# A change to a kernel

A Trainium2 kernel in Tile. Each change is traced through the code before it is run; then its result is given, and at the end why.

## The inputs

From the reference program:

~~~python
kernel_name = 'mk_hybrid_d1_jaxref_r4_7a97df'
~~~

The reference program's inputs, by name, type and shape:

~~~text
L0_attn_a_x: float32 [8, 512, 256]
L0_attn_a_c_attn_w: float32 [768, 256]
L0_attn_a_c_attn_b: float32 [768]
L0_attn_a_q2l_w: float32 [32, 16]
L0_attn_a_q2l_b: float32 [32]
L0_attn_a_kv2l_w: float32 [32, 16]
L0_attn_a_kv2l_b: float32 [32]
L0_attn_a_l2o_w: float32 [16, 32]
L0_attn_a_l2o_b: float32 [16]
L0_attn_a_wqk_w: float32 [32, 32]
L0_attn_a_wqk_b: float32 [32]
L0_attn_a_cproj_w: float32 [256, 256]
L0_attn_a_cproj_b: float32 [256]
L0_attn_b_gamma: float32 [256]
L0_attn_b_beta: float32 [256]
L0_attn_b_in_w: float32 [256, 1024]
L0_attn_b_conv_w: float32 [512, 4]
L0_attn_b_conv_b: float32 [512]
L0_attn_b_xproj_w: float32 [512, 96]
L0_attn_b_dt_w: float32 [64, 512]
L0_attn_b_dt_b: float32 [512]
L0_attn_b_A_log: float32 [512, 16]
L0_attn_b_D_skip: float32 [512]
L0_attn_b_conv_w_b: float32 [512, 4]
L0_attn_b_conv_b_b: float32 [512]
L0_attn_b_xproj_w_b: float32 [512, 96]
L0_attn_b_dt_w_b: float32 [64, 512]
L0_attn_b_dt_b_b: float32 [512]
L0_attn_b_A_log_b: float32 [512, 16]
L0_attn_b_D_skip_b: float32 [512]
L0_attn_b_merge_w: float32 [1024, 512]
L0_attn_b_out_w: float32 [512, 256]
L0_ffn_w_gate: float32 [704, 256]
L0_ffn_w_up: float32 [704, 256]
L0_ffn_w_down: float32 [256, 704]
~~~

## The kernel

This version passes the check below. Parts that the changes do not touch are left out, as marked.

~~~python
from contextlib import ExitStack
import numpy as np
import concourse.bass as bass
import concourse.tile as tile
from concourse import mybir
from concourse._compat import with_exitstack
F32 = mybir.dt.float32
FPR = mybir.dt.float32r
BF16 = mybir.dt.bfloat16
I32 = mybir.dt.int32
AF = mybir.ActivationFunctionType
ALU = mybir.AluOpType
AX = mybir.AxisListType
P = 128
T = 512
C = 256
NT = T // P
NH = 16
HD = 16
LAT = 32
INNER = 512
ND = INNER // P
NS = 16
DTR = 64
FF = 704
HF = FF // 2
NEG = -1.0e30
_PRE = "L0_attn_a_", "L0_attn_b_", "L0_ffn_"
def shape_constants():
# ... lines 30 to 33 left out
    cos = np.tile(cos.T, (4, 1))
    sin = np.tile(sin.T, (4, 1))
# ... lines 36 to 39 left out
    lo = np.where(p[None, :] < p[:, None], NEG, 0.0).astype(np.float32)
# ... lines 41 to 52 left out
def tile_hybrid(ctx: ExitStack, tc: tile.TileContext, w: dict, consts: bass.AP, out: bass.AP):
    nc = tc.nc
    V, S, G, PE = nc.vector, nc.scalar, nc.gpsimd, nc.tensor
    x_in = w["x"]
    B = x_in.shape[0]
    _, offs = shape_constants()
    cp = ctx.enter_context(tc.tile_pool(name="cp", bufs=1))
    wk = ctx.enter_context(tc.tile_pool(name="wk", bufs=2))
    ps = ctx.enter_context(tc.tile_pool(name="ps", bufs=4, space=bass.MemoryType.PSUM))
    dr = ctx.enter_context(tc.tile_pool(name="dr", bufs=2, space=bass.MemoryType.DRAM))
    cnt = [0]
    TB = 5
    TC = 6
    NH4 = 3
    NKS = 1
    def const(shape, dt, tag):
        return cp.tile(shape, dt, tag=tag, name=tag)
    def work(shape, dt, tag, bufs=2):
        cnt[0] += 1
        return wk.tile(shape, dt, tag=tag, name=f"{tag}_{cnt[0]}", bufs=bufs)
    BANKS = {"pa": 2, "pb": 3, "pp": 1, "y0": 1, "y1": 1}
    def psum(tag="pb"):
        cnt[0] += 1
        return ps.tile([P, 512], F32, tag=tag, name=f"{tag}_{cnt[0]}", bufs=BANKS[tag])
    def mm(o, L, R, start=True, stop=True, **kw):
        if isinstance(L, tuple):
            PE.matmul(o, L[0], R[0], start=start, stop=False, **kw)
            PE.matmul(o, L[0], R[1], start=False, stop=False, **kw)
            PE.matmul(o, L[1], R[0], start=False, stop=stop, **kw)
        else:
            PE.matmul(o, L, R, start=start, stop=stop, **kw)
    nkeep = offs["up"][0]
# ... lines 85 to 88 left out
    def cview(n):
        o, k = offs[n]
        return cst[:, o : o + k]
# ... lines 92 to 94 left out
    idb = const([P, P], BF16, "idb")
    upb = const([P, P], BF16, "upb")
# ... lines 97 to 104 left out
    def transpose(o, i, n=None):
        k = i.shape[0]
        PE.transpose(o, i, ident[:k, :k])
    def split_rows(dst, row, n):
        hl = work([1, 2, 512], FPR, "h", NH4)
        S.copy(hl[:, 0, :n], row)
        V.tensor_tensor(hl[:, 1, :n], row, hl[:, 0, :n].bitcast(F32), ALU.subtract)
        nc.sync.dma_start(dst[0:1, :n].bitcast(F32), hl[:, 0, :n].bitcast(F32))
        nc.sync.dma_start(dst[1:2, :n].bitcast(F32), hl[:, 1, :n].bitcast(F32))
    wv = [const([P, 2, 256], FPR, f"wv{i}") for i in range(2)]
    wcp = const([P, 2, 256], F32, "wcp")
    bf2 = const([2, C], FPR, "bf2")
    bcol = const([P, 4, 4], F32, "bcol")
    wqk_d = dr.tile([4, 4, P, 2, 2, P], F32, tag="wqkd", name="wqk_d", bufs=1)
    win_d = dr.tile([8, P, 2, P], F32, tag="wind", name="win_d", bufs=1)
    wqkT = const([P, P], F32, "wqkT")
    wqkb = const([P, 1], F32, "wqkb")
    VW = HD + 1
    vs = const([P, NT, NH * VW + 16], F32, "vs")
    G.memset(vs, 1.0)
    ksts = [const([98, 4, T], FPR, f"kst{i}") for i in range(NKS)]
    for kst in ksts:
        V.tensor_copy(kst[96:98, :, :], ones[96:98, 0:1, None].to_broadcast([2, 4, T]))
    def prep_attention():
        caw = work([P, 6, C], F32, "u", 2)
# ... lines 130 to 146 left out
        nc.sync.dma_start(l2r, w["l2o_w"].rearrange("d l -> l d"), allow_slow_non_contiguous=True)
        k2n = work([LAT, HD], F32, "k2n", 1)
        nc.sync.dma_start(k2n, w["kv2l_w"])
        k2b = work([LAT, 1], F32, "k2b", 1)
        nc.sync.dma_start(k2b, w["kv2l_b"].rearrange("(d o) -> d o", o=1), allow_slow_non_contiguous=True)
        lbc = work([P, 2], F32, "lbc", 1)
        for h in range(4):
            s = slice(h * LAT, (h + 1) * LAT)
            nc.sync.dma_start(lbc[s, 0:1], w["q2l_b"].rearrange("(d o) -> d o", o=1), allow_slow_non_contiguous=True)
            nc.sync.dma_start(lbc[s, 1:2], w["kv2l_b"].rearrange("(d o) -> d o", o=1), allow_slow_non_contiguous=True)
        cpb = work([1, C], F32, "tmp", TB)
        nc.sync.dma_start(cpb, w["cproj_b"].rearrange("(o d) -> o d", o=1))
        isq = float(np.float32(LAT) ** np.float32(-0.5))
        V.tensor_scalar(wqkb, wqkb, isq, None, ALU.mult)
        V.tensor_scalar(wqr, wqr, isq, None, ALU.mult)
        def blockdiag(dst, src, mask, n, k):
            V.tensor_tensor(
                dst.rearrange("p (h k) -> p h k", h=n),
                src[:, None, :].to_broadcast([P, n, k]),
                mask[:, :, None].to_broadcast([P, n, k]),
                ALU.mult,
            )
# ... lines 169 to 175 left out
        V.tensor_copy(k2e.rearrange("p (h k) -> p h k", h=8), k2n[:, None, :].to_broadcast([LAT, 8, HD]))
        V.tensor_copy(l2e.rearrange("p (h k) -> p h k", h=8), l2r[:, None, :].to_broadcast([LAT, 8, HD]))
        pm = psum()
        PE.matmul(pm[:, :HD], k2e, l2r, start=True, stop=True)
        msb = work([P, HD], F32, "msb", 1)
        V.tensor_copy(msb, pm[:, :HD])
        bdm = work([P, P], F32, "hff", 2)
        blockdiag(bdm, msb, m8, 8, HD)
        for half in range(2):
            for q, (bd, base) in enumerate(((bdq, 0), (bdk, 2))):
                st = [work([P, 2, 2, 2, P], FPR, "h", NH4) for _ in range(2)]
                for ct in range(2):
                    o = psum()
                    PE.matmul(o[:, :256], caw[:, base + half, ct * P : (ct + 1) * P], bd, start=True, stop=True)
                    og = o[:, :256].rearrange("p (g l) -> p g l", g=2)
                    oe = og.rearrange("p g (l two) -> p g l two", two=2)
                    wr = work([P, 2, P], F32, "tmp", TB)
                    we = wr.rearrange("p g (l two) -> p g l two", two=2)
                    V.tensor_scalar(we[:, :, :, 0], oe[:, :, :, 1], -1.0, None, ALU.mult)
                    V.tensor_copy(we[:, :, :, 1], oe[:, :, :, 0])
                    for r, src in ((0, og), (1, wr)):
                        S.copy(st[r][:, :, 0, ct, :], src)
                        V.tensor_tensor(st[r][:, :, 1, ct, :], src, st[r][:, :, 0, ct, :].bitcast(F32), ALU.subtract)
                for r in range(2):
                    for g in range(2):
                        nc.sync.dma_start(wqk_d[2 * q + r, half * 2 + g], st[r][:, g].bitcast(F32))
            for ct in range(2):
                o = psum()
                PE.matmul(o[:, :P], caw[:, 4 + half, ct * P : (ct + 1) * P], bdm, start=True, stop=True)
                hs = slice(half * P, (half + 1) * P)
                S.copy(wv[0][:, ct, hs], o[:, :P])
                V.tensor_tensor(wv[1][:, ct, hs], o[:, :P], wv[0][:, ct, hs].bitcast(F32), ALU.subtract)
        for q, (bd, base) in enumerate(((bdq, 0), (bdk, 2))):
            for g in range(4):
                o = psum()
                PE.matmul(o[:, 0:1], bd[:, (g % 2) * P : (g % 2 + 1) * P], cab[:, base + g // 2 : base + g // 2 + 1],
                          start=True, stop=True)
                V.tensor_tensor(bcol[:, 2 * q, g : g + 1], o[:, 0:1], lbc[:, q : q + 1], ALU.add)
            o = psum()
            PE.matmul(o[:, 0:4], rot, bcol[:, 2 * q, :], start=True, stop=True)
            V.tensor_copy(bcol[:, 2 * q + 1, :], o[:, 0:4])
        cpw = work([P, 2, C], F32, "tmp", TB)
        nc.sync.dma_start(cpw, w["cproj_w"].rearrange("(a p) c -> p a c", p=P))
        for ct in range(2):
# ... lines 220 to 228 left out
        for half in range(2):
# ... lines 230 to 233 left out
        for half in range(2):
# ... lines 235 to 237 left out
        split_rows(bf2, row[:, :C], C)
    def newton_rsqrt(dst, v, n, th):
        q = work([P, n], F32, "nrq" + th, 2)
        V.tensor_scalar(dst.bitcast(I32), v.bitcast(I32), -0.5, 1597463007.0, ALU.mult, ALU.add)
        for _ in range(3):
            V.tensor_tensor(q, dst, dst, ALU.mult)
            V.tensor_tensor(q, q, v, ALU.mult)
            V.tensor_scalar(q, q, -0.5, 1.5, ALU.mult, ALU.add)
            V.tensor_tensor(dst, dst, q, ALU.mult)
    def layernorm(dst, src, th=""):
        st = work([P, NT, 6], F32, "lnst" + th, 2)
        mv = work([P, NT, 2], F32, "lnmv" + th, 2)
        for i in range(NT):
            V.bn_stats(st[:, i, :], src[:, i, :])
        for i in range(NT):
            V.bn_aggr(mv[:, i, :], st[:, i, :])
        ve = work([P, NT], F32, "lnve" + th, 2)
        r = work([P, NT], F32, "lnr" + th, 2)
        V.tensor_scalar(ve, mv[:, :, 1], 1e-5, None, ALU.add)
        newton_rsqrt(r, ve, NT, th)
        nm = work([P, NT], F32, "lnnm" + th, 2)
        V.tensor_tensor(nm, mv[:, :, 0], r, ALU.mult)
        V.tensor_scalar(nm, nm, -1.0, None, ALU.mult)
        for i in range(NT):
            S.activation(dst[:, i, :], src[:, i, :], AF.Identity, bias=nm[:, i : i + 1], scale=r[:, i : i + 1])
    def token_transpose(dst, src, lo=None, tag="pb"):
        for ct in range(2):
            o = psum(tag)
            for i in range(NT):
                transpose(o[:, i * P : (i + 1) * P], src[:, i, ct * P : (ct + 1) * P])
            S.copy(dst[:, ct, :], o)
            if lo is not None:
                V.tensor_tensor(lo[:, ct, :], o, dst[:, ct, :].bitcast(F32), ALU.subtract)
    def attention(b, scr):
        xn = work([P, NT, C], F32, "xn", 1)
        nc.sync.dma_start(xn, x_in[b].rearrange("(a p) c -> p a c", p=P))
        layernorm(xn, xn)
        yield
        xT = [work([P, 2, T], FPR, "xT", 1), work([P, 2, T], FPR, "xTl", 1)]
        token_transpose(xT[0], xn, xT[1], "pa")
        for i in range(NT):
            o = psum("pa")
            ti = slice(i * P, (i + 1) * P)
            for ct in range(2):
                mm(o[:, :C], (xT[0][:, ct, ti], xT[1][:, ct, ti]), (wv[0][:, ct, :], wv[1][:, ct, :]), start=(ct == 0), stop=(ct == 1))
            S.copy(vs[:, i, : NH * VW].rearrange("p (h d) -> p h d", h=NH)[:, :, :HD],
                   o[:, :C].rearrange("p (h d) -> p h d", h=NH))
        y = work([P, NT, NH, HD], F32, "xn", 1)
        yield
        for g in range(4):
            yield from attention_group(b, g, xT, y)
        for i in range(NT):
            yf = y[:, i].rearrange("p h d -> p (h d)")
            o = psum("pa")
            for ct in range(2):
                transpose(o[:, ct * P : (ct + 1) * P], yf[:, ct * P : (ct + 1) * P])
            yT = work([P, 2, P], F32, "yT", 2)
            S.copy(yT.rearrange("p a t -> p (a t)"), o[:, :C])
            o = psum("pa")
            for ct in range(2):
                mm(o[:, :C], yT[:, ct, :], wcp[:, ct, :], start=(ct == 0), stop=False)
            PE.matmul(o[:, :C], onesr, bf2[:, :C], start=False, stop=True)
            xr = work([P, C], F32, "yT", 2)
            nc.sync.dma_start(xr, x_in[b, i * P : (i + 1) * P, :])
            V.tensor_tensor(xr, o[:, :C], xr, ALU.add)
            nc.sync.dma_start(scr["x1"][i * P : (i + 1) * P, :], xr)
            yield
    def roped(xT, g, q):
        ts_ = []
        for r, tab in ((0, cos_t), (1, sin_t)):
            wp = work([P, 2, 2, P], FPR, "wp", 2)
            nc.sync.dma_start(wp.bitcast(F32), wqk_d[2 * q + r, g])
            o = psum("pa")
            for ct in range(2):
                mm(o, (wp[:, 0, ct, :], wp[:, 1, ct, :]), (xT[0][:, ct, :], xT[1][:, ct, :]), start=(ct == 0), stop=(ct == 1))
            t = work([P, T], F32, "tmp", TB)
            V.scalar_tensor_tensor(t, o, bcol[:, 2 * q + r, g : g + 1], tab, ALU.add, ALU.mult)
            ts_.append(t)
        G.tensor_tensor(ts_[0], ts_[0], ts_[1], ALU.add)
        return ts_[0]
    def stack(dst, hl, order, g):
        cnt[0] += 1
        d = dr.tile([4, LAT, 2, T], F32, tag="hld", name=f"hld_{cnt[0]}", bufs=4)
        nc.sync.dma_start(d.rearrange("h l a t -> (h l) a t"), hl.bitcast(F32))
        for r, k in enumerate(order):
            nc.sync.dma_start(dst[r * LAT : (r + 1) * LAT, :, :].bitcast(F32), d[:, :, k, :].rearrange("h l t -> l h t"))
    def attention_group(b, g, xT, y):
        k = roped(xT, g, 1)
        kst = ksts[g % NKS]
        qst = work([98, 4, T], FPR, "qst", NKS)
        hl = work([P, 2, T], FPR, "hl", 1)
        S.copy(hl[:, 0, :], k)
        G.tensor_tensor(hl[:, 1, :], k, hl[:, 0, :].bitcast(F32), ALU.subtract)
        stack(kst, hl, (0, 0, 1), g)
        yield
        q = roped(xT, g, 0)
        o = psum("pa")
        PE.matmul(o, wqkT, q, start=True, stop=True)
        hl = work([P, 2, T], FPR, "hl", 1)
        S.activation(hl[:, 0, :], o, AF.Identity, bias=wqkb[:, 0:1])
        V.scalar_tensor_tensor(hl[:, 1, :], o, wqkb[:, 0:1], hl[:, 0, :].bitcast(F32), ALU.add, ALU.subtract)
        stack(qst, hl, (0, 1, 0), g)
        yield
        M = work([P, 4, NT], F32, "mx", 2)
        def scores(o, j, qt):
            n = (qt + 1) * P
            PE.matmul(o[:, :n], qst[:96, j, qt * P : (qt + 1) * P], kst[:96, j, :n], start=True, stop=False)
            PE.matmul(o[:, qt * P : n], idb, upb, start=False, stop=True)
            V.tensor_reduce(M[:, j, qt : qt + 1], o[:, :n], AX.X, ALU.max, negate=True)
        for j in range(4):
            for qt in range(NT - 1, -1, -1):
                scores(psum("pa"), j, qt)
            yield
        o = psum("pa")
        transpose(o[:16, :P], M.rearrange("p a h -> p (a h)"))
        mhl = work([16, 2, P], FPR, "yT", 2)
        S.copy(mhl[:, 0, :], o[:16, :P])
        V.tensor_tensor(mhl[:, 1, :], o[:16, :P], mhl[:, 0, :].bitcast(F32), ALU.subtract)
        cnt[0] += 1
        md = dr.tile([2, 4, NT, P], F32, tag="md", name=f"md_{cnt[0]}", bufs=4)
        nc.sync.dma_start(md.rearrange("a h q p -> (h q) a p"), mhl.bitcast(F32))
        nc.sync.dma_start(qst[96:98, :, :].bitcast(F32), md.rearrange("a h q p -> a h (q p)"))
        yield
        po = psum("pa")
        for kt in range(NT):
            pts = []
            n = (NT - kt) * P
            for j in range(4):
                o = psum("pa")
                PE.matmul(o[:, :n], kst[:, j, kt * P : (kt + 1) * P], qst[:, j, kt * P :], start=True, stop=False)
                PE.matmul(o[:, :P], idb, lob, start=False, stop=True)
                pt = work([P, T], F32, "pt", 4)
                S.activation(pt[:, :n], o[:, :n], AF.Exp)
                pts.append(pt)
            for j in range(4):
                h = g * 4 + j
                PE.matmul(
                    po[j * 32 : (j + 1) * 32, kt * P :], vs[:, kt, h * VW : h * VW + 32], pts[j][:, :n],
                    start=(kt == 0), stop=(kt == NT - 1), tile_position=(0, j * 32),
                )
            yield
        osb = work([P, T], F32, "tmp", TB)
        S.copy(osb, po)
        o = psum("pa")
        for i in range(NT):
            transpose(o[:, i * P : (i + 1) * P], osb[:, i * P : (i + 1) * P])
        o4 = o.rearrange("p (i h d) -> p i h d", i=NT, h=4)
        rd = work([P, NT, 4, 1], F32, "rd", 2)
        V.reciprocal(rd, o4[:, :, :, HD : HD + 1])
        V.tensor_tensor(y[:, :, g * 4 : (g + 1) * 4, :], o4[:, :, :, :HD], rd.to_broadcast([P, NT, 4, HD]), ALU.mult)
    def fp4(dst, src, n, tag, twice=False, pp=P):
        nb = n // 16
        eng = G
        mx = work([P, FF // 16], F32, "qmx", 2)[:pp, :nb]
        s3 = src.rearrange("p (b k) -> p b k", k=16)
        V.tensor_reduce(mx, s3, AX.X, ALU.max, apply_absolute_value=True)
        ns = work([P, FF // 16], F32, "qns", 2)[:pp, :nb]
        V.tensor_scalar(ns, mx, -1.0 / 6.0, -2e-12 if twice else -1e-12, ALU.mult, ALU.min)
        rs = work([P, FF // 16], F32, "qrs", 2)[:pp, :nb]
        V.reciprocal(rs, ns)
        V.tensor_scalar(rs, rs, 1.0 - 2.0**-23, None, ALU.mult)
        v = work([P, FF], F32, "qv", 2)[:pp, :n]
        a = work([P, FF], F32, "qa", 1)[:pp, :n]
        eng.tensor_tensor(v.rearrange("p (b k) -> p b k", k=16), s3, rs[:, :, None].to_broadcast([pp, nb, 16]), ALU.mult)
        V.tensor_scalar(a.bitcast(I32), v.bitcast(I32), 0x7F800000, None, ALU.bitwise_and)
        V.tensor_scalar(a, a, 1.0, 1.5 * 2.0**22, ALU.max, ALU.mult)
        V.tensor_tensor(v, a, v, ALU.add)
        V.tensor_tensor(v, v, a, ALU.subtract)
        eng.tensor_tensor(dst.rearrange("p (b k) -> p b k", k=16), v.rearrange("p (b k) -> p b k", k=16),
                          ns[:, :, None].to_broadcast([pp, nb, 16]), ALU.mult)
    wgu = const([P, 2, 2, FF], F32, "wgu")
    wdn = const([P, 6, C], F32, "wdn")
    def prep_ffn():
        for k, nm in enumerate(("w_gate", "w_up")):
            for hb in range(2):
                st = work([88, 2, 2, C], F32, "h", NH4)
                nc.sync.dma_start(
                    st.rearrange("p a e c -> p (a e) c"),
                    w[nm][hb * HF : (hb + 1) * HF, :].rearrange("(a p) c -> p a c", p=88),
                )
                for a in range(2):
                    sa = st[:, a].rearrange("p e c -> p (e c)")
                    fp4(sa, sa, 2 * C, "qw", pp=88)
                q = st.rearrange("p a e c -> p (a e c)")
                for ct in range(2):
                    o = psum()
                    for a in range(4):
                        transpose(o[:, a * 88 : (a + 1) * 88], q[:, a * C + ct * P : a * C + (ct + 1) * P])
                    S.copy(wgu[:, ct, k, hb * HF : (hb + 1) * HF], o[:, :HF])
        for a in range(2):
            q = work([P, FF], F32, "hff", 2)
            nc.sync.dma_start(q, w["w_down"][a * P : (a + 1) * P, :])
            fp4(q, q, FF, "qw")
            for half in range(2):
                o = psum()
                for k in range(3):
                    kt = half * 3 + k
                    n = min(P, FF - kt * P)
                    transpose(o[:n, k * P : (k + 1) * P], q[:, kt * P : kt * P + n])
                for k in range(3):
                    kt = half * 3 + k
                    n = min(P, FF - kt * P)
                    S.copy(wdn[:n, kt, a * P : (a + 1) * P], o[:n, k * P : (k + 1) * P])
    def ffn(src, dst):
        xn = work([P, NT, C], F32, "fxn", 1)
        nc.sync.dma_start(xn, src.rearrange("(a p) c -> p a c", p=P))
        layernorm(xn, xn, "f")
        yield
        for i in range(0, NT, 2):
            sl = xn[:, i : i + 2, :].rearrange("p a c -> p (a c)")
            fp4(sl, sl, 2 * C, "qx")
            yield
        xT = work([P, 2, T], F32, "fxT", 1)
        token_transpose(xT, xn)
        hs_ = {}
        for i in range(NT + 1):
            if i < NT:
                h = hs_[i] = work([P, FF], F32, "hff", 2)
                ti = slice(i * P, (i + 1) * P)
                for half in range(2):
                    hs = slice(half * HF, (half + 1) * HF)
                    og, ou = psum(), psum()
                    for k, o in ((0, og), (1, ou)):
                        for ct in range(2):
                            mm(o[:, :HF], xT[:, ct, ti], wgu[:, ct, k, hs], start=(ct == 0), stop=(ct == 1))
                    S.activation(h[:, hs], og[:, :HF], AF.Tanh, scale=0.5)
                    V.scalar_tensor_tensor(h[:, hs], h[:, hs], 1.0, og[:, :HF], ALU.add, ALU.mult)
                    V.tensor_tensor(h[:, hs], h[:, hs], ou[:, :HF], ALU.mult)
                    yield
                fp4(h, h, FF, "qh", twice=True)
                yield
            if i == 0:
                continue
            i -= 1
            q = hs_.pop(i)
            hT = work([P, 6, P], F32, "hT", 1)
            for lo_, hi_ in ((0, 4), (4, 6)):
                o = psum()
                for kt in range(lo_, hi_):
                    n = min(P, FF - kt * P)
                    transpose(o[:n, (kt - lo_) * P : (kt - lo_ + 1) * P], q[:, kt * P : kt * P + n])
                if lo_ == 0:
                    S.copy(hT[:, 0:4, :].rearrange("p a t -> p (a t)"), o)
                else:
                    S.copy(hT[:, 4, :], o[:, :P])
                    S.copy(hT[:64, 5, :], o[:64, P : 2 * P])
            xr = work([P, C], F32, "xrf", 2)
            nc.sync.dma_start(xr, src[i * P : (i + 1) * P, :])
            o = psum()
            for kt in range(6):
                n = min(P, FF - kt * P)
                mm(o[:, :C], hT[:n, kt, :], wdn[:n, kt, :], start=(kt == 0), stop=(kt == 5))
            V.scalar_tensor_tensor(xr, o[:, :C], 0.5, xr, ALU.mult, ALU.add)
            nc.sync.dma_start(dst[i * P : (i + 1) * P, :], xr)
            yield
    bin_ = const([P, 8], F32, "bin")
    binh = const([P, 8], F32, "binh")
    wout_d = dr.tile([P, ND, C], F32, tag="woutd", name="wout_d", bufs=1)
    wxp_d = dr.tile([2, P, ND, 96], F32, tag="wxpd", name="wxp_d", bufs=1)
# ... lines 497 to 500 left out
    NA = 2
    TH = T // 2
# ... lines 503 to 509 left out
    G.memset(dbt, 1.0)
    def prep_mamba():
        gb = work([P, 2, 2], F32, "gb", 1)
        nc.sync.dma_start(gb[:, 0, :], w["gamma"].rearrange("(a p) -> p a", p=P), allow_slow_non_contiguous=True)
        nc.sync.dma_start(gb[:, 1, :], w["beta"].rearrange("(a p) -> p a", p=P), allow_slow_non_contiguous=True)
        o = psum()
        win = work([P, 2, 2 * INNER], F32, "dt", 2)
        nc.sync.dma_start(win, w["in_w"].rearrange("(a p) n -> p a n", p=P))
        for m in range(8):
            for ct in range(2):
                PE.matmul(o[:, m : m + 1], win[:, ct, m * P : (m + 1) * P], gb[:, 1, ct : ct + 1],
                          start=(ct == 0), stop=(ct == 1))
        V.tensor_copy(bin_, o[:, :8])
        V.tensor_scalar(binh, bin_, 0.5, None, ALU.mult)
        for ct in range(2):
            V.tensor_scalar(win[:, ct, :], win[:, ct, :], gb[:, 0, ct : ct + 1], None, ALU.mult)
        nc.sync.dma_start(win_d.rearrange("m p a n -> p a m n"), win.rearrange("p a (m n) -> p a m n", m=8))
        wout = work([P, ND, C], F32, "h", NH4)
        nc.sync.dma_start(wout, w["out_w"].rearrange("(a p) n -> p a n", p=P))
        V.tensor_scalar(wout, wout, 0.5, None, ALU.mult)
        nc.sync.dma_start(wout_d, wout)
        for d, sx in enumerate(("", "_b")):
            wxp = work([P, ND, 96], F32, "tmpA", 3)
            nc.sync.dma_start(wxp, w["xproj_w" + sx].rearrange("(a p) n -> p a n", p=P))
            V.tensor_scalar(wxp, wxp, 0.5, None, ALU.mult)
            V.tensor_scalar(wxp[:, :, DTR : DTR + NS], wxp[:, :, DTR : DTR + NS], 0.5, None, ALU.mult)
            nc.sync.dma_start(wxp_d[d], wxp)
            nc.sync.dma_start(Aneg[:, d], w["A_log" + sx].rearrange("(a p) n -> p a n", p=P))
            nc.sync.dma_start(Dh[:, d, :], w["D_skip" + sx].rearrange("(a p) -> p a", p=P), allow_slow_non_contiguous=True)
            nc.sync.dma_start(cw[:, d], w["conv_w" + sx].rearrange("(a p) k -> p a k", p=P))
            nc.sync.dma_start(cb[:, d, :], w["conv_b" + sx].rearrange("(a p) -> p a", p=P), allow_slow_non_contiguous=True)
        S.activation(Aneg, Aneg, AF.Exp)
        V.tensor_scalar(Aneg, Aneg, -1.0, None, ALU.mult)
        V.tensor_scalar(Dh, Dh, 0.5, None, ALU.mult)
    def conv(d, m, xs, dst):
        def tap(k):
            o = k if d == 0 else 6 - k
            return xs[:, o : o + T]
        acc = work([P, T], F32, "tmpB", TC)
        S.activation(acc, tap(3), AF.Identity, bias=cb[:, d, m : m + 1], scale=cw[:, d, m, 3:4])
        for k in range(3):
            V.scalar_tensor_tensor(acc, tap(k), cw[:, d, m, k : k + 1], acc, ALU.mult, ALU.add)
        S.activation(dst, acc, AF.Tanh, scale=0.5)
        V.scalar_tensor_tensor(dst, dst, 1.0, acc, ALU.add, ALU.mult)
    def mamba_pre(src, scr):
        xn = work([P, NT, C], F32, "fxn", 1)
        nc.sync.dma_start(xn, src.rearrange("(a p) c -> p a c", p=P))
        layernorm(xn, xn, "f")
        for i in range(NT):
            xr = work([P, C], F32, "xrf", 2)
            nc.sync.dma_start(xr, src[i * P : (i + 1) * P, :])
            G.tensor_tensor(xr, xr, xn[:, i, :], ALU.add)
            nc.sync.dma_start(scr["x3"][i * P : (i + 1) * P, :], xr)
        yield
        layernorm(xn, xn, "f")
        xT = work([P, 2, T], F32, "fxT", 1)
        token_transpose(xT, xn)
        yield
        for m in range(8):
            wp = work([P, 2, P], F32, "xrf", 2)
            nc.sync.dma_start(wp, win_d[m])
            o = psum()
            for ct in range(2):
                mm(o, wp[:, ct, :], xT[:, ct, :], start=(ct == 0), stop=(ct == 1))
            if m < ND:
                xs = xsb[m % 2]
                S.activation(xs[:, 3 : 3 + T], o, AF.Identity, bias=bin_[:, m : m + 1])
                yield
                for d in range(2):
                    xb = work([P, T], F32, "tmpB", TC)
                    conv(d, m, xs, xb)
                    nc.sync.dma_start(scr["xc"][4 * d + m], xb)
                    yield
            else:
                th = work([P, T], F32, "tmpB", TC)
                S.activation(th, o, AF.Tanh, bias=binh[:, m : m + 1], scale=0.5)
                zb = work([P, T], F32, "tmpB", TC)
                S.activation(zb, o, AF.Identity, bias=bin_[:, m : m + 1])
                V.scalar_tensor_tensor(zb, th, 1.0, zb, ALU.add, ALU.mult)
                nc.sync.dma_start(scr["sz"][m - ND], zb)
                yield
    def merge(scr):
        gt = []
        for mp in range(2):
            mg = [psum() for _ in range(2)]
            for kt in range(8):
                wp = work([P, 2 * P], F32, "tmpB", TC)
                nc.sync.dma_start(wp, w["merge_w"][kt * P : (kt + 1) * P, mp * 2 * P : (mp + 1) * 2 * P])
                yp = work([P, T], F32, "tmpB", TC)
                nc.sync.dma_start(yp, scr["y"][kt])
                for e in range(2):
                    mm(mg[e], wp[:, e * P : (e + 1) * P], yp, start=(kt == 0), stop=(kt == 7))
            for e in range(2):
                sz = work([P, T], F32, "tmpB", TC)
                nc.sync.dma_start(sz, scr["sz"][2 * mp + e])
                V.tensor_tensor(sz, mg[e], sz, ALU.mult)
                gt.append(sz)
            yield
        wout = work([P, ND, C], F32, "fxT", 1)
        nc.sync.dma_start(wout, wout_d)
        for i in range(NT):
            o = psum()
            xr = work([P, C], F32, "xrf", 2)
            nc.sync.dma_start(xr, scr["x3"][i * P : (i + 1) * P, :])
            for kt in range(ND):
                mm(o[:, :C], gt[kt][:, i * P : (i + 1) * P], wout[:, kt, :], start=(kt == 0), stop=(kt == ND - 1))
            V.tensor_tensor(xr, o[:, :C], xr, ALU.add)
            nc.sync.dma_start(scr["x4"][i * P : (i + 1) * P, :], xr)
            yield
    def ssm_prep(b, d, scr):
        u = work([P, ND, T], F32, "u", 2)
        nc.sync.dma_start(u, scr["xc"][4 * d : 4 * d + 4].rearrange("m p t -> p m t"))
        sx = ("", "_b")[d]
        wxp = work([P, ND, 96], F32, "tmpA", 3)
        nc.sync.dma_start(wxp, wxp_d[d])
        wdt = work([DTR + 1, INNER], F32, "tmpA", 3)
        nc.sync.dma_start(wdt[:DTR, :], w["dt_w" + sx])
        nc.sync.dma_start(wdt[DTR : DTR + 1, :], w["dt_b" + sx].rearrange("(o n) -> o n", o=1))
        o = psum("pp")
        for m in range(ND):
            mm(o[:96, :], wxp[:, m, :], u[:, m, :], start=(m == 0), stop=(m == ND - 1))
        S.copy(dbt[:DTR, :], o[:DTR, :])
        bc = work([32, T], F32, "tmpA", 3)
        S.copy(bc, o[DTR:96, :])
        bcd = dr.tile([NS, 2, T], F32, tag="bcd", name=f"bcd_{b}_{d}", bufs=3)
        nc.sync.dma_start(bcd.rearrange("n k t -> k n t"), bc)
        dt = work([P, ND, T], F32, "dt", 2)
        prep[(b, d)] = dt, u, bcd
        for m in range(ND):
            o = psum("pp")
            PE.matmul(o, wdt[:, m * P : (m + 1) * P], dbt, start=True, stop=True)
            ex = work([P, T], F32, "tmpA", 3)
            lg = work([P, T], F32, "tmpA", 3)
            S.activation(dt[:, m, :], o, AF.Relu)
            S.activation(ex, o, AF.Abs)
            S.activation(ex, ex, AF.Exp, scale=-1.0)
            S.activation(lg, ex, AF.Ln, bias=1.0)
            G.tensor_tensor(dt[:, m, :], dt[:, m, :], lg, ALU.add)
            V.tensor_scalar(lg, ex, 1.0, -1.0, ALU.add, ALU.add)
            G.tensor_tensor(ex, ex, lg, ALU.subtract)
            V.tensor_tensor(dt[:, m, :], dt[:, m, :], ex, ALU.add)
            G.tensor_tensor(u[:, m, :], dt[:, m, :], u[:, m, :], ALU.mult)
            yield
    def ssm(b, d, scr):
        dt, u, bcd = prep[(b, d)]
        lo, z = (1, 0) if d == 0 else (0, TH)
# ... lines 656 to 703 left out
    def scratch(b):
        def d(n, shape):
            return dr.tile(shape, F32, tag="s" + n, name=f"s{n}_{b}", bufs=5)
        return {"x1": d("x1", [T, C]), "x2": d("x2", [T, C]), "x3": d("x3", [T, C]), "x4": d("x4", [T, C]),
                "xc": d("xc", [8, P, T]), "sz": d("sz", [4, P, T]), "y": d("y", [8, P, T])}
    def thread_a(b):
        if b < B:
            scrs[b] = scratch(b)
            yield from attention(b, scrs[b])
    def thread_b(done, new):
        if 0 <= done < B:
            yield from merge(scrs[done])
            yield from ffn(scrs[done]["x4"], out[done])
        if new < B:
            if new == 0:
                prep_ffn()
            yield from ffn(scrs[new]["x1"], scrs[new]["x2"])
            if new == 0:
                prep_mamba()
            yield from mamba_pre(scrs[new]["x2"], scrs[new])
    def interleave(*gens):
        runs = []
        for n, g in gens:
            runs.append([0.0, n, g])
        tot = max(n for n, _ in gens)
        for r in range(tot):
            for run in runs:
                run[0] += run[1] / tot
                while run[0] >= 1.0 - 1e-9:
                    run[0] -= 1.0
                    next(run[2], None)
            yield
        for run in runs:
            for _ in run[2]:
                yield
    def thread_s(b):
        for d in range(2):
            nb, nd = (b, 1) if d == 0 else (b + 1, 0)
            nxt = ssm_prep(nb, nd, scrs[nb]) if nb < B else iter(())
            for k, _ in enumerate(ssm(b, d, scrs[b])):
                if k >= PREP_AT and k % 2 == 0:
                    next(nxt, None)
                yield
            for _ in nxt:
                pass
    NA_, NB_, NS_ = 54, 110, 64
    PREP_AT = 14
    prep = {}
    prep_attention()
    scrs = {}
    for _ in thread_a(0):
        pass
    for _ in interleave((NA_, thread_a(1)), (NB_ // 2, thread_b(-1, 0))):
        pass
    for _ in ssm_prep(0, 0, scrs[0]):
        pass
    for _ in interleave((NA_, thread_a(2)), (NB_ // 2, thread_b(-1, 1))):
        pass
    for b in range(B):
        for _ in interleave((NS_, thread_s(b)), (NA_, thread_a(b + 3)), (NB_, thread_b(b - 1, b + 2))):
            pass
    for _ in thread_b(B - 1, B):
        pass
_A = ["x", "c_attn_w", "c_attn_b", "q2l_w", "q2l_b", "kv2l_w", "kv2l_b", "l2o_w", "l2o_b", "wqk_w", "wqk_b", "cproj_w", "cproj_b"]
_M = ["gamma", "beta", "in_w", "conv_w", "conv_b", "xproj_w", "dt_w", "dt_b", "A_log", "D_skip", "conv_w_b", "conv_b_b",
      "xproj_w_b", "dt_w_b", "dt_b_b", "A_log_b", "D_skip_b", "merge_w", "out_w"]
_F = ["w_gate", "w_up", "w_down"]
_INS = [("L0_attn_a_" + n, n) for n in _A] + [("L0_attn_b_" + n, n) for n in _M] + [("L0_ffn_" + n, n) for n in _F]
def kernel(**inputs):
# ... lines 773 to 779 left out
    for full, short in _INS:
        a = _np.ascontiguousarray(inputs[full])
        arrays[f"in_{short}"] = a
        args[short] = nc.dram_tensor(f"in_{short}", a.shape, _mybir.dt.from_np(a.dtype), kind="ExternalInput").ap()
    ct, _ = shape_constants()
    arrays["consts"] = ct
    cst = nc.dram_tensor("consts", ct.shape, _mybir.dt.from_np(ct.dtype), kind="ExternalInput").ap()
    shape = arrays["in_x"].shape
    out = nc.dram_tensor("out_0", shape, _mybir.dt.from_np(_np.dtype("float32")), kind="ExternalOutput").ap()
# ... lines 789 to 793 left out
~~~

## The check

Each version is built for the chip and then run in the instruction-level simulator with its race detector on. The run must end, and the outputs must be finite and agree with the reference within bounds. A version can fail by a data race, a semaphore race, a deadlock, NaN or inf, wrong values, a read of memory that it has not written, or a refusal by the build. The simulator fills memory that was never written with NaN and refuses most reads of bytes that still belong to an earlier tile. Tile gives a tile its slot at its first write; tiles of one tag take their slots in the order in which the code first writes them, while other ready work may be reordered; a deadlock over slots is found when the kernel is built.

## Change 1, to the kernel above

~~~diff
--- before.py
+++ after.py
@@ -1,3 +1,4 @@
+import itertools
 from contextlib import ExitStack
 import numpy as np
 import concourse.bass as bass
@@ -61,8 +62,9 @@
     ps = ctx.enter_context(tc.tile_pool(name="ps", bufs=4, space=bass.MemoryType.PSUM))
     dr = ctx.enter_context(tc.tile_pool(name="dr", bufs=2, space=bass.MemoryType.DRAM))
     cnt = [0]
-    TB = 5
+    TB = 4
     TC = 6
+    XB = 3
     NH4 = 3
     NKS = 1
     def const(shape, dt, tag):
@@ -70,7 +72,7 @@
     def work(shape, dt, tag, bufs=2):
         cnt[0] += 1
         return wk.tile(shape, dt, tag=tag, name=f"{tag}_{cnt[0]}", bufs=bufs)
-    BANKS = {"pa": 2, "pb": 3, "pp": 1, "y0": 1, "y1": 1}
+    BANKS = {"pa": 1, "po": 1, "pb": 3, "pp": 1, "y0": 1, "y1": 1}
     def psum(tag="pb"):
         cnt[0] += 1
         return ps.tile([P, 512], F32, tag=tag, name=f"{tag}_{cnt[0]}", bufs=BANKS[tag])
@@ -111,11 +113,11 @@
         V.tensor_tensor(hl[:, 1, :n], row, hl[:, 0, :n].bitcast(F32), ALU.subtract)
         nc.sync.dma_start(dst[0:1, :n].bitcast(F32), hl[:, 0, :n].bitcast(F32))
         nc.sync.dma_start(dst[1:2, :n].bitcast(F32), hl[:, 1, :n].bitcast(F32))
-    wv = [const([P, 2, 256], FPR, f"wv{i}") for i in range(2)]
+    wv = const([P, 2, 256], F32, "wv")
     wcp = const([P, 2, 256], F32, "wcp")
     bf2 = const([2, C], FPR, "bf2")
     bcol = const([P, 4, 4], F32, "bcol")
-    wqk_d = dr.tile([4, 4, P, 2, 2, P], F32, tag="wqkd", name="wqk_d", bufs=1)
+    wqk_d = dr.tile([2, 4, P, 2, 2, P], F32, tag="wqkd", name="wqk_d", bufs=1)
     win_d = dr.tile([8, P, 2, P], F32, tag="wind", name="win_d", bufs=1)
     wqkT = const([P, P], F32, "wqkT")
     wqkb = const([P, 1], F32, "wqkb")
@@ -154,7 +156,7 @@
             s = slice(h * LAT, (h + 1) * LAT)
             nc.sync.dma_start(lbc[s, 0:1], w["q2l_b"].rearrange("(d o) -> d o", o=1), allow_slow_non_contiguous=True)
             nc.sync.dma_start(lbc[s, 1:2], w["kv2l_b"].rearrange("(d o) -> d o", o=1), allow_slow_non_contiguous=True)
-        cpb = work([1, C], F32, "tmp", TB)
+        cpb = work([1, C], F32, "yT", 2)
         nc.sync.dma_start(cpb, w["cproj_b"].rearrange("(o d) -> o d", o=1))
         isq = float(np.float32(LAT) ** np.float32(-0.5))
         V.tensor_scalar(wqkb, wqkb, isq, None, ALU.mult)
@@ -183,28 +185,22 @@
         blockdiag(bdm, msb, m8, 8, HD)
         for half in range(2):
             for q, (bd, base) in enumerate(((bdq, 0), (bdk, 2))):
-                st = [work([P, 2, 2, 2, P], FPR, "h", NH4) for _ in range(2)]
+                st = work([P, 2, 2, 2, P], F32, "h", NH4)
                 for ct in range(2):
                     o = psum()
                     PE.matmul(o[:, :256], caw[:, base + half, ct * P : (ct + 1) * P], bd, start=True, stop=True)
                     og = o[:, :256].rearrange("p (g l) -> p g l", g=2)
                     oe = og.rearrange("p g (l two) -> p g l two", two=2)
-                    wr = work([P, 2, P], F32, "tmp", TB)
-                    we = wr.rearrange("p g (l two) -> p g l two", two=2)
+                    we = st[:, :, 1, ct, :].rearrange("p g (l two) -> p g l two", two=2)
+                    S.copy(st[:, :, 0, ct, :], og)
                     V.tensor_scalar(we[:, :, :, 0], oe[:, :, :, 1], -1.0, None, ALU.mult)
                     V.tensor_copy(we[:, :, :, 1], oe[:, :, :, 0])
-                    for r, src in ((0, og), (1, wr)):
-                        S.copy(st[r][:, :, 0, ct, :], src)
-                        V.tensor_tensor(st[r][:, :, 1, ct, :], src, st[r][:, :, 0, ct, :].bitcast(F32), ALU.subtract)
-                for r in range(2):
-                    for g in range(2):
-                        nc.sync.dma_start(wqk_d[2 * q + r, half * 2 + g], st[r][:, g].bitcast(F32))
+                for g in range(2):
+                    nc.sync.dma_start(wqk_d[q, half * 2 + g], st[:, g])
             for ct in range(2):
                 o = psum()
                 PE.matmul(o[:, :P], caw[:, 4 + half, ct * P : (ct + 1) * P], bdm, start=True, stop=True)
-                hs = slice(half * P, (half + 1) * P)
-                S.copy(wv[0][:, ct, hs], o[:, :P])
-                V.tensor_tensor(wv[1][:, ct, hs], o[:, :P], wv[0][:, ct, hs].bitcast(F32), ALU.subtract)
+                S.copy(wv[:, ct, half * P : (half + 1) * P], o[:, :P])
         for q, (bd, base) in enumerate(((bdq, 0), (bdk, 2))):
             for g in range(4):
                 o = psum()
@@ -260,32 +256,45 @@
         V.tensor_scalar(nm, nm, -1.0, None, ALU.mult)
         for i in range(NT):
             S.activation(dst[:, i, :], src[:, i, :], AF.Identity, bias=nm[:, i : i + 1], scale=r[:, i : i + 1])
-    def token_transpose(dst, src, lo=None, tag="pb"):
+    def token_transpose(dst, src, tag="pb"):
         for ct in range(2):
             o = psum(tag)
             for i in range(NT):
                 transpose(o[:, i * P : (i + 1) * P], src[:, i, ct * P : (ct + 1) * P])
             S.copy(dst[:, ct, :], o)
-            if lo is not None:
-                V.tensor_tensor(lo[:, ct, :], o, dst[:, ct, :].bitcast(F32), ALU.subtract)
     def attention(b, scr):
         xn = work([P, NT, C], F32, "xn", 1)
         nc.sync.dma_start(xn, x_in[b].rearrange("(a p) c -> p a c", p=P))
         layernorm(xn, xn)
         yield
-        xT = [work([P, 2, T], FPR, "xT", 1), work([P, 2, T], FPR, "xTl", 1)]
-        token_transpose(xT[0], xn, xT[1], "pa")
+        xT = work([P, 2, T], F32, "xT", 1)
+        token_transpose(xT, xn, "pa")
+        yield
+        lat = yield from latents(xT, 0)
         for i in range(NT):
             o = psum("pa")
-            ti = slice(i * P, (i + 1) * P)
             for ct in range(2):
-                mm(o[:, :C], (xT[0][:, ct, ti], xT[1][:, ct, ti]), (wv[0][:, ct, :], wv[1][:, ct, :]), start=(ct == 0), stop=(ct == 1))
+                mm(o[:, :C], xT[:, ct, i * P : (i + 1) * P], wv[:, ct, :], start=(ct == 0), stop=(ct == 1))
             S.copy(vs[:, i, : NH * VW].rearrange("p (h d) -> p h d", h=NH)[:, :, :HD],
                    o[:, :C].rearrange("p (h d) -> p h d", h=NH))
         y = work([P, NT, NH, HD], F32, "xn", 1)
         yield
         for g in range(4):
-            yield from attention_group(b, g, xT, y)
+            ahead = latents(xT, g + 1) if g < 3 else iter(())
+            nxt = None
+            for k, _ in enumerate(heads(g, lat, y)):
+                if k % 2 == 0:
+                    try:
+                        next(ahead)
+                    except StopIteration as e:
+                        nxt = e.value or nxt
+                yield
+            while nxt is None and g < 3:
+                try:
+                    next(ahead)
+                except StopIteration as e:
+                    nxt = e.value
+            lat = nxt
         for i in range(NT):
             yf = y[:, i].rearrange("p h d -> p (h d)")
             o = psum("pa")
@@ -303,50 +312,58 @@
             nc.sync.dma_start(scr["x1"][i * P : (i + 1) * P, :], xr)
             yield
     def roped(xT, g, q):
+        wp = work([P, 2, 2, P], F32, "wp", 2)
+        nc.sync.dma_start(wp, wqk_d[q, g])
         ts_ = []
         for r, tab in ((0, cos_t), (1, sin_t)):
-            wp = work([P, 2, 2, P], FPR, "wp", 2)
-            nc.sync.dma_start(wp.bitcast(F32), wqk_d[2 * q + r, g])
-            o = psum("pa")
+            o = psum("pp")
             for ct in range(2):
-                mm(o, (wp[:, 0, ct, :], wp[:, 1, ct, :]), (xT[0][:, ct, :], xT[1][:, ct, :]), start=(ct == 0), stop=(ct == 1))
+                mm(o, wp[:, r, ct, :], xT[:, ct, :], start=(ct == 0), stop=(ct == 1))
             t = work([P, T], F32, "tmp", TB)
             V.scalar_tensor_tensor(t, o, bcol[:, 2 * q + r, g : g + 1], tab, ALU.add, ALU.mult)
             ts_.append(t)
         G.tensor_tensor(ts_[0], ts_[0], ts_[1], ALU.add)
         return ts_[0]
-    def stack(dst, hl, order, g):
+    def spill(hl):
         cnt[0] += 1
-        d = dr.tile([4, LAT, 2, T], F32, tag="hld", name=f"hld_{cnt[0]}", bufs=4)
+        d = dr.tile([4, LAT, 2, T], F32, tag="hld", name=f"hld_{cnt[0]}", bufs=6)
         nc.sync.dma_start(d.rearrange("h l a t -> (h l) a t"), hl.bitcast(F32))
+        return d
+    def stack(dst, d, order):
         for r, k in enumerate(order):
             nc.sync.dma_start(dst[r * LAT : (r + 1) * LAT, :, :].bitcast(F32), d[:, :, k, :].rearrange("h l t -> l h t"))
-    def attention_group(b, g, xT, y):
+    def latents(xT, g):
         k = roped(xT, g, 1)
-        kst = ksts[g % NKS]
-        qst = work([98, 4, T], FPR, "qst", NKS)
+        yield
         hl = work([P, 2, T], FPR, "hl", 1)
         S.copy(hl[:, 0, :], k)
         G.tensor_tensor(hl[:, 1, :], k, hl[:, 0, :].bitcast(F32), ALU.subtract)
-        stack(kst, hl, (0, 0, 1), g)
+        kd = spill(hl)
         yield
         q = roped(xT, g, 0)
-        o = psum("pa")
+        yield
+        o = psum("pp")
         PE.matmul(o, wqkT, q, start=True, stop=True)
         hl = work([P, 2, T], FPR, "hl", 1)
         S.activation(hl[:, 0, :], o, AF.Identity, bias=wqkb[:, 0:1])
         V.scalar_tensor_tensor(hl[:, 1, :], o, wqkb[:, 0:1], hl[:, 0, :].bitcast(F32), ALU.add, ALU.subtract)
-        stack(qst, hl, (0, 1, 0), g)
+        qd = spill(hl)
+        yield
+        return kd, qd
+    def heads(g, lat, y):
+        kst = ksts[g % NKS]
+        qst = work([98, 4, T], FPR, "qst", NKS)
+        stack(kst, lat[0], (0, 0, 1))
+        stack(qst, lat[1], (0, 1, 0))
         yield
         M = work([P, 4, NT], F32, "mx", 2)
-        def scores(o, j, qt):
-            n = (qt + 1) * P
-            PE.matmul(o[:, :n], qst[:96, j, qt * P : (qt + 1) * P], kst[:96, j, :n], start=True, stop=False)
-            PE.matmul(o[:, qt * P : n], idb, upb, start=False, stop=True)
-            V.tensor_reduce(M[:, j, qt : qt + 1], o[:, :n], AX.X, ALU.max, negate=True)
         for j in range(4):
             for qt in range(NT - 1, -1, -1):
-                scores(psum("pa"), j, qt)
+                o = psum("pa")
+                n = (qt + 1) * P
+                PE.matmul(o[:, :n], qst[:96, j, qt * P : (qt + 1) * P], kst[:96, j, :n], start=True, stop=False)
+                PE.matmul(o[:, qt * P : n], idb, upb, start=False, stop=True)
+                V.tensor_reduce(M[:, j, qt : qt + 1], o[:, :n], AX.X, ALU.max, negate=True)
             yield
         o = psum("pa")
         transpose(o[:16, :P], M.rearrange("p a h -> p (a h)"))
@@ -358,7 +375,7 @@
         nc.sync.dma_start(md.rearrange("a h q p -> (h q) a p"), mhl.bitcast(F32))
         nc.sync.dma_start(qst[96:98, :, :].bitcast(F32), md.rearrange("a h q p -> a h (q p)"))
         yield
-        po = psum("pa")
+        po = psum("po")
         for kt in range(NT):
             pts = []
             n = (NT - kt) * P
@@ -378,13 +395,14 @@
             yield
         osb = work([P, T], F32, "tmp", TB)
         S.copy(osb, po)
-        o = psum("pa")
+        o = psum("po")
         for i in range(NT):
             transpose(o[:, i * P : (i + 1) * P], osb[:, i * P : (i + 1) * P])
         o4 = o.rearrange("p (i h d) -> p i h d", i=NT, h=4)
         rd = work([P, NT, 4, 1], F32, "rd", 2)
         V.reciprocal(rd, o4[:, :, :, HD : HD + 1])
         V.tensor_tensor(y[:, :, g * 4 : (g + 1) * 4, :], o4[:, :, :, :HD], rd.to_broadcast([P, NT, 4, HD]), ALU.mult)
+        yield
     def fp4(dst, src, n, tag, twice=False, pp=P):
         nb = n // 16
         eng = G
@@ -481,7 +499,7 @@
                 else:
                     S.copy(hT[:, 4, :], o[:, :P])
                     S.copy(hT[:64, 5, :], o[:64, P : 2 * P])
-            xr = work([P, C], F32, "xrf", 2)
+            xr = work([P, C], F32, "xrf", XB)
             nc.sync.dma_start(xr, src[i * P : (i + 1) * P, :])
             o = psum()
             for kt in range(6):
@@ -552,21 +570,21 @@
         S.activation(dst, acc, AF.Tanh, scale=0.5)
         V.scalar_tensor_tensor(dst, dst, 1.0, acc, ALU.add, ALU.mult)
     def mamba_pre(src, scr):
-        xn = work([P, NT, C], F32, "fxn", 1)
+        xn = work([P, NT, C], F32, "mxn", 1)
         nc.sync.dma_start(xn, src.rearrange("(a p) c -> p a c", p=P))
-        layernorm(xn, xn, "f")
+        layernorm(xn, xn, "m")
         for i in range(NT):
-            xr = work([P, C], F32, "xrf", 2)
+            xr = work([P, C], F32, "xrf", XB)
             nc.sync.dma_start(xr, src[i * P : (i + 1) * P, :])
             G.tensor_tensor(xr, xr, xn[:, i, :], ALU.add)
             nc.sync.dma_start(scr["x3"][i * P : (i + 1) * P, :], xr)
         yield
-        layernorm(xn, xn, "f")
-        xT = work([P, 2, T], F32, "fxT", 1)
+        layernorm(xn, xn, "m")
+        xT = work([P, 2, T], F32, "mxT", 1)
         token_transpose(xT, xn)
         yield
         for m in range(8):
-            wp = work([P, 2, P], F32, "xrf", 2)
+            wp = work([P, 2, P], F32, "xrf", XB)
             nc.sync.dma_start(wp, win_d[m])
             o = psum()
             for ct in range(2):
@@ -589,33 +607,40 @@
                 nc.sync.dma_start(scr["sz"][m - ND], zb)
                 yield
     def merge(scr):
-        gt = []
-        for mp in range(2):
-            mg = [psum() for _ in range(2)]
-            for kt in range(8):
-                wp = work([P, 2 * P], F32, "tmpB", TC)
-                nc.sync.dma_start(wp, w["merge_w"][kt * P : (kt + 1) * P, mp * 2 * P : (mp + 1) * 2 * P])
-                yp = work([P, T], F32, "tmpB", TC)
-                nc.sync.dma_start(yp, scr["y"][kt])
-                for e in range(2):
-                    mm(mg[e], wp[:, e * P : (e + 1) * P], yp, start=(kt == 0), stop=(kt == 7))
-            for e in range(2):
-                sz = work([P, T], F32, "tmpB", TC)
-                nc.sync.dma_start(sz, scr["sz"][2 * mp + e])
-                V.tensor_tensor(sz, mg[e], sz, ALU.mult)
+        for th in range(2):
+            tr = slice(th * TH, (th + 1) * TH)
+            gt = []
+            for mp in range(2):
+                mg = psum()
+                for k2 in range(0, 8, 2):
+                    wp = work([P, 2, 2 * P], F32, "tmpB", TC)
+                    nc.sync.dma_start(wp, w["merge_w"][k2 * P : (k2 + 2) * P, mp * 2 * P : (mp + 1) * 2 * P].rearrange("(a p) n -> p a n", p=P))
+                    yp = work([P, 2, TH], F32, "tmpB", TC)
+                    nc.sync.dma_start(yp, scr["y"][k2 : k2 + 2, :, tr].rearrange("m p t -> p m t"))
+                    for a in range(2):
+                        for e in range(2):
+                            mm(mg[:, e * TH : (e + 1) * TH], wp[:, a, e * P : (e + 1) * P], yp[:, a, :],
+                               start=(k2 + a == 0 and e == 0), stop=(k2 + a == 7 and e == 1))
+                    yield
+                sz = work([P, 2, TH], F32, "tmpB", TC)
+                nc.sync.dma_start(sz, scr["sz"][2 * mp : 2 * mp + 2, :, tr].rearrange("m p t -> p m t"))
+                V.tensor_tensor(sz.rearrange("p m t -> p (m t)"), mg, sz.rearrange("p m t -> p (m t)"), ALU.mult)
                 gt.append(sz)
-            yield
-        wout = work([P, ND, C], F32, "fxT", 1)
-        nc.sync.dma_start(wout, wout_d)
-        for i in range(NT):
-            o = psum()
-            xr = work([P, C], F32, "xrf", 2)
-            nc.sync.dma_start(xr, scr["x3"][i * P : (i + 1) * P, :])
-            for kt in range(ND):
-                mm(o[:, :C], gt[kt][:, i * P : (i + 1) * P], wout[:, kt, :], start=(kt == 0), stop=(kt == ND - 1))
-            V.tensor_tensor(xr, o[:, :C], xr, ALU.add)
-            nc.sync.dma_start(scr["x4"][i * P : (i + 1) * P, :], xr)
-            yield
+            wo = []
+            for a in range(2):
+                wo.append(work([P, 2, C], F32, "tmpB", TC))
+                nc.sync.dma_start(wo[a], wout_d[:, 2 * a : 2 * a + 2, :])
+            for i in range(2):
+                o = psum()
+                xr = work([P, C], F32, "xrf", XB)
+                rows = slice((2 * th + i) * P, (2 * th + i + 1) * P)
+                nc.sync.dma_start(xr, scr["x3"][rows, :])
+                for kt in range(ND):
+                    mm(o[:, :C], gt[kt // 2][:, kt % 2, i * P : (i + 1) * P], wo[kt // 2][:, kt % 2, :],
+                       start=(kt == 0), stop=(kt == ND - 1))
+                V.tensor_tensor(xr, o[:, :C], xr, ALU.add)
+                nc.sync.dma_start(scr["x4"][rows, :], xr)
+                yield
     def ssm_prep(b, d, scr):
         u = work([P, ND, T], F32, "u", 2)
         nc.sync.dma_start(u, scr["xc"][4 * d : 4 * d + 4].rearrange("m p t -> p m t"))
@@ -710,17 +735,21 @@
         if b < B:
             scrs[b] = scratch(b)
             yield from attention(b, scrs[b])
+    def both(*gens):
+        gens = list(gens)
+        while gens:
+            for g in list(gens):
+                try:
+                    next(g)
+                except StopIteration:
+                    gens.remove(g)
+                else:
+                    yield
     def thread_b(done, new):
-        if 0 <= done < B:
-            yield from merge(scrs[done])
-            yield from ffn(scrs[done]["x4"], out[done])
-        if new < B:
-            if new == 0:
-                prep_ffn()
-            yield from ffn(scrs[new]["x1"], scrs[new]["x2"])
-            if new == 0:
-                prep_mamba()
-            yield from mamba_pre(scrs[new]["x2"], scrs[new])
+        d, n = 0 <= done < B, new < B
+        yield from both(*([merge(scrs[done])] if d else []), *([ffn(scrs[new]["x1"], scrs[new]["x2"])] if n else []))
+        yield from both(*([ffn(scrs[done]["x4"], out[done])] if d else []),
+                        *([mamba_pre(scrs[new]["x2"], scrs[new])] if n else []))
     def interleave(*gens):
         runs = []
         for n, g in gens:
@@ -746,10 +775,12 @@
                 yield
             for _ in nxt:
                 pass
-    NA_, NB_, NS_ = 54, 110, 64
+    NA_, NB_, NS_ = 64, 90, 64
     PREP_AT = 14
     prep = {}
     prep_attention()
+    prep_ffn()
+    prep_mamba()
     scrs = {}
     for _ in thread_a(0):
         pass
@@ -757,10 +788,12 @@
         pass
     for _ in ssm_prep(0, 0, scrs[0]):
         pass
-    for _ in interleave((NA_, thread_a(2)), (NB_ // 2, thread_b(-1, 1))):
+    first = thread_s(0)
+    for _ in interleave((NS_ // 2, itertools.islice(first, NS_ // 2)), (NA_, thread_a(2)), (NB_ // 2, thread_b(-1, 1))):
         pass
     for b in range(B):
-        for _ in interleave((NS_, thread_s(b)), (NA_, thread_a(b + 3)), (NB_, thread_b(b - 1, b + 2))):
+        s_ = (NS_ // 2, first) if b == 0 else (NS_, thread_s(b))
+        for _ in interleave(s_, (NA_, thread_a(b + 3)), (NB_, thread_b(b - 1, b + 2))):
             pass
     for _ in thread_b(B - 1, B):
         pass
~~~

### Trace

1. The diff, in order.
- `itertools` import; `TB` 5 to 4; new `XB = 3` for `xrf`.
- `BANKS`: `pa` 2 to 1, new `po` 1.
- `wv` becomes one F32 tile; `wqk_d` shrinks to two leading entries.
- `cpb` moves from `tmp` to `yT`; the prep loop writes one F32 `st`.
- `token_transpose` loses `lo`.
- Attention splits into `latents` and `heads`, with one group of lookahead; `roped` moves to `pp`; `hld` gets 6 buffers; `po` gets its own bank.
- `mamba_pre` gets tags `mxn`, `mxT` and suffix `m`.
- `merge` is rewritten by token halves, with two accumulations in one bank.
- `both` interleaves merge with FFN, then FFN with mamba; the preps move forward; `first` starts `thread_s(0)` early.

2. PSUM space: pa 1 + po 1 + pb 3 + pp 1 + y0 1 + y1 1 = 8 banks of 2 KiB. That is exactly the chip's eight.

3. Prep layout. `st` is [P, g, r, ct, 128]. `S.copy(st[:, :, 0, ct, :], og)` fills r=0 and the two vector lines fill the odd and even elements of r=1, so all of `st` is written before `nc.sync.dma_start(wqk_d[q, half * 2 + g], st[:, g])`. Source and destination are both [P,2,2,128]. `roped` reads `wp[:, r, ct, :]` from `wqk_d[q, g]`: the same order, q=0 from `bdq` and q=1 from `bdk`. `wv[:, ct, half*P:...]` is filled for both halves and both ct. The operands are now plain F32, as in the FFN matmuls, so dropping the hi/lo terms does not drop mantissa bits by itself.

4. Could `token_transpose(xT, xn, "pa")` bind "pa" to a removed parameter? The third parameter is now `tag`, so it selects the bank, and the other callers keep the default `pb`.

5. Lookahead generator. `heads` yields 1 after stacking, 4 for scores, 1 after the max, 4 for kt and 1 at the end: 11, k = 0..10. `next(ahead)` runs at k = 0,2,4,6,8,10. `latents` yields four times, so k=8 raises StopIteration carrying `(kd, qd)`. At k=10 the exhausted generator gives None, and `nxt = e.value or nxt` keeps the pair. For g=3 the empty iterator gives None and `while nxt is None and g < 3` does not run. Group 0 gets its pair through `yield from`.

6. Slots in attention.
- `tmp`, 4 slots: `roped` holds two; its result lives over one yield; `osb` adds one. The peak is at most 3.
- `hl`, 1 slot: the k tile's last reader is its spill, traced before the q tile's first write.
- `hld`, 6: the current pair is read at the start of `heads`, before the next pair is spilled.
- `qst`: rows 0:96 come from three `stack` writes, rows 96:98 from `md`, before the full 98-row matmul reads. `kst` rows 96:98 hold ones.
- `xn`: `y` first writes after the transposes of the earlier `xn` tile.

7. Does one `pa` bank deadlock? While `po` accumulates over four kt trips, score tiles `o` are evacuated by Exp one by one. `po` no longer occupies `pa`. The later `o = psum("po")` is first written by transposes of `osb`, which follows the copy out of `po`; the old tile's last reader therefore precedes the new tile's writer. `pp` is shared with `ssm_prep`, but neither holds a `pp` tile over a yield: each `o` is read in the step that makes it.

8. Merge accumulation. In `mg`, k2=0, a=0, e=0 has start True on columns 0:256; e=1 has start False on 256:512. The Trainium skill's PSUM page says a starting matmul clears the bits of the whole bank on its quadrants, and a later non-starting one overwrites where bits are clear. So e=1's first write overwrites and sets its bits. At a=1 both accumulate; the last trip, k2=6, a=1, e=1, stops. No second start clears e=0's partial sum. Could e=1's first matmul be issued ahead of e=0's? Both read the same `wp` and `yp`, become ready together, and follow code order on TensorE; that page also states matmuls complete in program order.

9. Merge shapes. `wp` is [P,2,256] and `yp` [P,2,256], 2 KiB each, the `tmpB` size. `sz` holds e-major columns matching `mg`. `gt[kt // 2][:, kt % 2, i*P:(i+1)*P]` covers channel blocks 0..3 with i = 0,1 inside 256 tokens. `wo[0]` and `wo[1]` cover `wout_d` blocks 0:2 and 2:4. Row slices are 0,1 for th=0 and 2,3 for th=1: all four `x4` blocks are written.

10. Slots across `both`.
- `pb`, 3: `mg` survives merge's yields; FFN holds `og` and `ou` together. 1+2 = 3, and the next pair waits only for readers traced earlier. FFN's transposes and down projection take one at a time. In the second phase FFN peaks at 2 inside a step, and mamba's `o` does not survive a yield.
- `tmpB`, 6: merge peaks at two `gt` plus two `wo` = 4; FFN takes none. Mamba runs in the other phase with two per step. Any use in `ssm` lies in lines left out.
- `xrf`, 3: each use is finished inside its step.
- `fxn`/`fxT` belong only to FFN and `mxn`/`mxT` only to mamba, so the second phase has no single-slot tile wanted by both. `hff` serves one FFN at a time.

11. Who writes before the reads? FFN(done) reads `x4` after the first `both` drains merge. `mamba_pre` reads `x2` after FFN(new) in that same `both`. Merge of b-1 reads `y` written by the end of the preceding outer iteration. `prep_ffn` and `prep_mamba` finish tracing before `thread_a(0)`.

12. Early `first`. `mamba_pre(0)` and `ssm_prep(0, 0)` precede it. `islice(first, 32)` takes 32 steps, then the remainder continues in outer trip b=0; an exhausted islice does not pull more. Could `ssm_prep(1, 0)` read `xc` before `mamba_pre(1)` is traced? It starts at k >= 14 of d=1, after all of d=0. With `NS_` 64 over two directions, 32 steps end at d=0. The loop itself is left out, but reaching that read early would need d=0 to yield at most 17 times.

13. Space per partition: `mxn` and `mxT` add 8192 bytes, `xrf` 1024, the small `m` tiles roughly 512; `xTl` returns 4096, `wv` 2048, `tmp` 2048. Growth is about 1.5 KiB; the total cannot be formed with constants left out. `cpb`'s 1 KiB fits a `yT` slot; lines 220 to 237 are left out, so any other `yT` use there is unseen.

14. No printed line shows a fault. The riskiest new access is the shared `mg` bank, closed by `start=(k2 + a == 0 and e == 0)`; the next is three live `pb` tiles against three slots. Residual risk is SBUF room and the omitted `ssm` and prep lines. The forecast is a pass.

Verdict before the run: it passes the check (chance of passing: 79 in 100).

### Result

The version passed the check.

## Why change 1 passed

A near version deadlocked:

~~~text
DeadlockException: Deadlock detected!
Tile fxn_2398_9575 (needed by I-9576, InstDMACopy from kernel.py::574) is waiting for a slot of tag 'fxn' of pool 'wk' (bufs=1); all of that tag's slots are held by fxn_2386_9510.
Tile xrf_2449_9815 (needed by I-9816, InstDMACopy from kernel.py::588) is waiting for a slot of tag 'xrf' of pool 'wk' (bufs=4); all of that tag's slots are held by xrf_2405_9611, xrf_2406_9615, xrf_2407_9619, xrf_2408_9623.
Tile h_3468_14468 (needed by I-14469, InstTensorCopy from kernel.py::701) is waiting for a slot of tag 'h' of pool 'wk' (bufs=3); all of that tag's slots are held by h_3420_14274, h_3438_14348, h_3452_14402.
[cut]
~~~

From that version to this one:

~~~diff
--- before.py
+++ after.py
@@ -63,7 +63,7 @@
     dr = ctx.enter_context(tc.tile_pool(name="dr", bufs=2, space=bass.MemoryType.DRAM))
     cnt = [0]
-    TB = 5
+    TB = 4
     TC = 6
-    XB = 4
+    XB = 3
     NH4 = 3
     NKS = 1
@@ -157,5 +157,5 @@
             nc.sync.dma_start(lbc[s, 0:1], w["q2l_b"].rearrange("(d o) -> d o", o=1), allow_slow_non_contiguous=True)
             nc.sync.dma_start(lbc[s, 1:2], w["kv2l_b"].rearrange("(d o) -> d o", o=1), allow_slow_non_contiguous=True)
-        cpb = work([1, C], F32, "tmp", TB)
+        cpb = work([1, C], F32, "yT", 2)
         nc.sync.dma_start(cpb, w["cproj_b"].rearrange("(o d) -> o d", o=1))
         isq = float(np.float32(LAT) ** np.float32(-0.5))
@@ -466,5 +466,5 @@
             fp4(sl, sl, 2 * C, "qx")
             yield
-        xT = work([P, 2, T], F32, "fxT", 2)
+        xT = work([P, 2, T], F32, "fxT", 1)
         token_transpose(xT, xn)
         hs_ = {}
@@ -571,7 +571,7 @@
         V.scalar_tensor_tensor(dst, dst, 1.0, acc, ALU.add, ALU.mult)
     def mamba_pre(src, scr):
-        xn = work([P, NT, C], F32, "fxn", 1)
+        xn = work([P, NT, C], F32, "mxn", 1)
         nc.sync.dma_start(xn, src.rearrange("(a p) c -> p a c", p=P))
-        layernorm(xn, xn, "f")
+        layernorm(xn, xn, "m")
         for i in range(NT):
             xr = work([P, C], F32, "xrf", XB)
@@ -580,6 +580,6 @@
             nc.sync.dma_start(scr["x3"][i * P : (i + 1) * P, :], xr)
         yield
-        layernorm(xn, xn, "f")
-        xT = work([P, 2, T], F32, "fxT", 2)
+        layernorm(xn, xn, "m")
+        xT = work([P, 2, T], F32, "mxT", 1)
         token_transpose(xT, xn)
         yield
@@ -621,5 +621,5 @@
                         for e in range(2):
                             mm(mg[:, e * TH : (e + 1) * TH], wp[:, a, e * P : (e + 1) * P], yp[:, a, :],
-                               start=(k2 + a == 0 and e == 0), stop=(k2 + a == 7))
+                               start=(k2 + a == 0 and e == 0), stop=(k2 + a == 7 and e == 1))
                     yield
                 sz = work([P, 2, TH], F32, "tmpB", TC)
~~~

The place most likely to break is the second `both(...)`, which alternates `ffn(scrs[done]["x4"], out[done])` with `mamba_pre(...)`. Each keeps a normalized `xn` over yields. In the passing version `mamba_pre` uses `work([P, NT, C], F32, "mxn", 1)`, its own tag, so FFN's `fxn` has one owner at a time; `"mxT"` and the `"m"` suffix do the same for the transposed tile and the small layernorm tiles; `xrf` and `pb` stay shared.

The near version gave both generators `fxn` with one buffer. Its message says one `fxn` tile waits for a slot held by another. Line 574 is the load at the head of `mamba_pre`, as the hunk that starts at line 571 shows, and `ffn` is the only other user of the tag. The last reads of FFN's tile are its `token_transpose`, in its fourth step; mamba's `token_transpose` is in its second. Both write `pb` tiles, which are first written in code order, so FFN's last reads wait behind mamba's transposes, and those wait for mamba's `fxn` tile. The `xrf` and `h` waits likely follow from that; `xrf` had four buffers there and three pass here, so its count was not the cause.

The deciding rule is Tile's slot rule together with the message: a one-buffer tag cannot serve two generators that each hold a tile over a yield when the first tile's last reads must follow work that needs the second tile. `fxT` had two buffers there and is not named in the printed part of the message. The build stopped, so nothing reached a chip. Which separate edit alone suffices was not run.

The trace in hindsight. Step 10 decided it: "`fxn`/`fxT` belong only to FFN and `mxn`/`mxT` only to mamba". That is true of the printed code. Step 10's "FFN takes none. Mamba runs in the other phase" is sound too, and "each use is finished inside its step" holds for `xrf`. Step 7's "neither holds a `pp` tile over a yield" also holds. Steps 10, 12 and 13 leaned on left-out lines (`ssm`, the constants, `yT` uses in prep). The pass settles, for the simulator, the space, the `tmpB` slots, the early `first`, and merge's two halves sharing one bank.

To carry over. When two generators that ran in sequence are interleaved, list each single-buffer tag whose tile either one keeps over a yield, and check that the other never writes a tile of that tag in the same phase.
